# A change to a kernel

A Trainium2 kernel in raw Bass. Each change is traced through the code before it is run; then its result is given, and at the end why.

## The inputs

The reference program's inputs, by name, type and shape:

~~~text
x: float32 [128, 128, 128]
adj: float32 [128, 128, 128]
nodemask: float32 [128, 128]
L0_gnn_W1: float32 [5, 128, 256]
L0_gnn_b1: float32 [5, 256]
L0_gnn_W2: float32 [5, 256, 128]
L0_gnn_b2: float32 [5, 128]
L0_gnn_fusion_w: float32 [5]
L1_gnn_Wq: float32 [128, 128]
L1_gnn_Wk: float32 [128, 128]
L1_gnn_Wv: float32 [128, 128]
L1_gnn_Wo: float32 [128, 128]
L1_gnn_bo: float32 [128]
L2_gnn_W: float32 [128, 128]
L2_gnn_b: float32 [128]
L3_gnn_weight: float32 [5, 128, 128]
L3_gnn_w_ih: float32 [384, 128]
L3_gnn_w_hh: float32 [384, 128]
L3_gnn_b_ih: float32 [384]
L3_gnn_b_hh: float32 [384]
~~~

## The kernel

This version passes the check below. Parts that the changes do not touch are left out, as marked.

~~~python
from contextlib import ExitStack
import concourse.bass as bass
from concourse import mybir
F32 = mybir.dt.float32
F32R = mybir.dt.float32r
ALU = mybir.AluOpType
ACT = mybir.ActivationFunctionType
AX_X = mybir.AxisListType.X
P = 128
GB = 4
NG = 2
W = GB * P
HEADS, DH = 8, 16
NN, NS = 25, 32
GROUPS = [list(range(25)), [0, 1, 2, 3, 4, 5, 6, 7, 8], [0, 9, 10, 11, 12, 13, 14],
          [6, 7, 8, 12, 13, 14], [3, 4, 5, 9, 10, 11]]
NK = len(GROUPS)
PAIR = GB * NG
SLOT = [sum(len(nodes) for nodes in GROUPS[1:c]) for c in range(NK + 1)]
NM = SLOT[NK]
NC = NN + NM
RUNS = [[(0, 1, NN, NN, 0)], [(0, 1, 9, 9, 0)], [(0, 1, 1, 1, 9), (9, 1, 6, 6, 10)], [(6, 2, 6, 3, 16)], [(3, 2, 6, 3, 22)]]
LAYERS = 5
LN_EPS, ADJ_EPS = 1e-5, 1e-6
SCALE = float(DH) ** -0.5
BANKS = 4
PAIRS = GB // 2
PER = dict(
# ... lines 29 to 37 left out
PER_GRU = dict(
    a_bin=1, nm3=1, x3=1, x3t_mm=1, h_first=1, h_mm=LAYERS - 1, h_tok=LAYERS - 1,
# ... lines 40 to 43 left out
LAG = 3
MERGE = dict(
# ... lines 46 to 54 left out
def attention_steps(half):
    at = (1, half)
    out = [(*at, "te", 0), (*at, "x1_t", 0), (*at, "qkv", 0)]
    for w in range(PAIRS):
        out += [(*at, "s", w)]
        for kind, j in (("max", 0), ("max", 1), ("t", 0), ("max", 2), ("t", 1), ("p", 0), ("max", 3), ("t", 2), ("p", 1),
                        ("t", 3), ("p", 2), ("p", 3)):
            out += [(*at, kind, BANKS * w + j)]
        out += [(*at, "a", w)]
    return out + [(*at, "u", 0), (*at, "u", 1), (*at, "n", 0), (*at, "n", 1), (*at, "on", 0), (*at, "wo", 0)]
def first_third_steps(half):
    end, last, pair = (1 - half, 1 - half), (2 - half, 1 - half), (0, 0)
    second = [(*last, "x2_t", 0), (*last, "l2_t", 0), (*last, "l2_agg", 0), (*end, "adj_t", 0), (*end, "l0_add", 0)]
    if half == 0:
        return [(*pair, "l0_deg", 0), (*last, "x2", 0), *second, (*pair, "l0_dinv", 0), (*pair, "l0_mask", 0), (*pair, "l0_row", 0),
                (*pair, "l0_turn", 0), (*pair, "l0_col", 0), (*pair, "l0_nat", 0), (*end, "x1", 0),
                (*pair, "l0_nat2", 0), (*pair, "l0_y", 0), (*pair, "l0_hid", 0), (*pair, "l0_hid", 1)]
    return [(*pair, "l0_z", 0), (*pair, "l0_zt", 0), (*pair, "l0_out", 0), (*last, "x2", 0), (*pair, "l0_fuse", 0),
            *second, (*end, "x1", 0)]
def gated_steps(half):
# ... lines 75 to 77 left out
    for n, (lag, g, layer) in enumerate(slots):
        def step(kind):
            return lag, g, kind, layer
        if n == 0:
# ... lines 82 to 90 left out
        else:
            out += [step("in"), (*other, "end", 0), (*new, "bin", 0), (*new, "x3", 0), step("z"),
                    (*new, "begin", 0), (*other, "out", 0), step("he"), step("h_new")]
    return out
def body_steps(merge):
    out = []
    for half in range(NG):
        threads = dict(A=iter(attention_steps(half)), B=iter(first_third_steps(half)), R=iter(gated_steps(half)))
        out += [(thread, *next(threads[thread])) for thread in merge[half]]
        assert all(next(left, None) is None for left in threads.values())
    return out
BODY = {engine: body_steps(merge) for engine, merge in MERGE.items()}
SLOTS = [(g, k) for thread, _, g, kind, k in BODY["tensor"] if kind == "agg"]
BEFORE = {slot: SLOTS[n - 1] for n, slot in enumerate(SLOTS)}
LAG_OF = {(g, k): lag for thread, lag, g, kind, k in BODY["tensor"] if kind == "agg"}
def gnn_stack_kernel(nc, x, adj, nodemask, W1, b1, W2, b2, fusion_w, Wq, Wk, Wv, Wo, bo, L2W, L2b,
                     Wl, w_ih, w_hh, b_ih, b_hh, out):
    NB = x.shape[0]
    ITERS = NB // (GB * NG)
    with ExitStack() as ctx:
        def sb(name, shape, dt=F32):
            return ctx.enter_context(nc.sbuf_tensor(name, shape, dt))
        def sem(name):
            return ctx.enter_context(nc.semaphore(name))
        S = {name: sem(name) for name in PER}
        SG = {name: [sem(f"{name}_g{g}") for g in range(NG)] for name in PER_GRU}
# ... lines 117 to 124 left out
        adjr_in = [sem(f"adjr_in{g}") for g in range(NG)]
        out_done = [sem(f"out_done{g}") for g in range(NG)]
        def wait(eng, name, it, k):
            eng.wait_ge(S[name], it * PER[name] + k)
        def wait_g(eng, name, g, it, k):
            eng.wait_ge(SG[name][g], it * PER_GRU[name] + k)
        def wait_before(eng, name, it, g):
            if it + g > 0:
                wait(eng, name, it + g - 1, PER[name] // NG * (NG - g))
        def program(eng, engine, steps, begun=(), first=None):
            for kind in begun:
                assert (0, kind) in [(lag, kind) for _, lag, g, kind, k in BODY[engine]]
            for it in range(ITERS + LAG):
                for thread, lag, g, kind, k in BODY[engine]:
                    if 0 <= it - lag < ITERS and not (it == 0 and kind in begun) and (it, it - lag, g, kind) != first:
                        steps(it - lag, g, kind, k)
        ident = sb("ident", [P, P])
        ident_small = sb("ident_small", [P, NS])
        member = sb("member", [P, NK, NS])
        member_p = sb("member_p", [P, NK])
        member_x = sb("member_x", [P, NK, NS])
        block_p = sb("block_p", [P, GB])
        head_p = sb("head_p", [P, HEADS])
        slot_p = sb("slot_p", [P, 2])
        sel = sb("sel", [P, GB, NS])
        grp = sb("grp", [P, NK])
        same = sb("same", [P, NM])
        half_neg = sb("half_neg", [P, NG, NK])
        stage = sb("stage", [P, 18, P])
        wT = sb("wT", [P, 18, P])
        WQ, WK, WV, WO, WL2, WHH, WIH, WL, MASK, BIAS = 0, 1, 2, 3, 4, 5, 8, 11, 16, 17
        comp_hi = sb("comp_hi", [P, LAYERS, 3 * P], F32R)
        comp_lo = sb("comp_lo", [P, LAYERS, 3 * P], F32R)
        whh_hi = sb("whh_hi", [P, 3, P], F32R)
        whh_lo = sb("whh_lo", [P, 3, P], F32R)
# ... lines 160 to 205 left out
        y2 = [sb(f"y2_{g}", [P, GB, P]) for g in range(NG)]
# ... lines 207 to 228 left out
        a_r = sb("a_r", [P, GB, P])
        x3 = [sb(f"x3_{g}", [P, GB, P]) for g in range(NG)]
        a_bin = [sb(f"a_bin_{g}", [P, GB, P]) for g in range(NG)]
        hT = [sb(f"hT_{g}", [P, W]) for g in range(NG)]
        h_tok = [sb(f"h_tok_{g}", [P, GB, P]) for g in range(NG)]
        h_hi = [sb(f"h_hi_{g}", [P, W], F32R) for g in range(NG)]
        h_lo = [sb(f"h_lo_{g}", [P, W], F32R) for g in range(NG)]
        agg_hi = [sb(f"agg_hi_{g}", [P, W], F32R) for g in range(NG)]
        agg_lo = [sb(f"agg_lo_{g}", [P, W], F32R) for g in range(NG)]
        tr = [sb(f"tr_{g}", [P, W]) for g in range(NG)]
        tz = [sb(f"tz_{g}", [P, W]) for g in range(NG)]
        un = [sb(f"un_{g}", [P, W]) for g in range(NG)]
        nn = [sb(f"nn_{g}", [P, W]) for g in range(NG)]
        hd = [sb(f"hd_{g}", [P, W]) for g in range(NG)]
        y4 = [sb(f"y4_{g}", [P, GB, P]) for g in range(NG)]
        x4 = [sb(f"x4_{g}", [P, GB, P]) for g in range(NG)]
        stats4 = [sb(f"stats4_{g}", [P, GB, 6]) for g in range(NG)]
        mv4 = [sb(f"mv4_{g}", [P, GB, 2]) for g in range(NG)]
        ve4 = [sb(f"ve4_{g}", [P, GB]) for g in range(NG)]
        rs4 = [sb(f"rs4_{g}", [P, GB]) for g in range(NG)]
        nm3 = [sb(f"nm3_{g}", [P, GB]) for g in range(NG)]
        nm4 = [sb(f"nm4_{g}", [P, GB]) for g in range(NG)]
        def bank(name):
            return ctx.enter_context(nc.psum_tensor(name, [P, 512], F32))
        Q = [bank(f"Q{j}") for j in range(BANKS)]
        M2, RT, RA, RB = (bank(n) for n in ("M2", "RT", "RA", "RB"))
        LAST = (ITERS - 1, NG - 1)
        def parts(it, g, k):
            if (it, g) == LAST and k >= LAYERS - 2:
                n = k - (LAYERS - 2)
                return [(slice(0, W // 2), (RT, RA, RB), n), (slice(W // 2, W), (Q[1], Q[2], Q[3]), n + 1)]
            return [(slice(0, W), (RT, RA, RB), 0)]
        def graphs(c):
            return range(c.start // P, c.stop // P)
        def cols(t):
            return t[:, :, :].rearrange("p b d -> p (b d)")
        def group_cols(t, c):
            if c == 0:
                return t[:, 0:PAIR * NN].rearrange("p (b n) -> p b n", b=PAIR)
            return t[:, PAIR * NN:PAIR * NC].rearrange("p (b n) -> p b n", b=PAIR)[:, :, SLOT[c]:SLOT[c + 1]]
        def group_slots(c):
            return slice(0, NN) if c == 0 else slice(NN + SLOT[c], NN + SLOT[c + 1])
        def per_graph(v):
            return v.unsqueeze(2).broadcast_to([P, GB, P])
        xr = x.rearrange("b n d -> n b d")
        ar = adj.rearrange("b n m -> n b m")
        outr = out.rearrange("b n d -> n b d")
        SQUARE_DMAS = 5
        WEIGHT_DMAS = 1 + 1 + 1 + 1 + 2
        BIAS_DMAS = 4
        FIRST_DMAS = 3
        def load_packed_x(eng, g, it):
            b0 = it * (NG * GB) + g * GB
            for b in range(GB):
                eng.dma_start(xs[g][NS * b:NS * b + NS, :], x[b0 + b, 0:NS, :]).then_inc(xs_in, 16)
        def load_packed_adj(eng, g, it):
            b0 = it * (NG * GB) + g * GB
            for b in range(GB):
                eng.dma_start(adjc[NS * b:NS * b + NS, g, :], adj[b0 + b, 0:NS, 0:NS]).then_inc(small_in, 16)
        block = ctx.enter_context(nc.Block())
        @block.sync
        def _(sp):
# ... lines 291 to 298 left out
            for h in range(2):
                sp.dma_start(W2s[:, :, h, :], W2[:, h * P:(h + 1) * P, :].rearrange("g e d -> e g d")).then_inc(first_in, 16)
            for i, w in enumerate((Wq, Wk, Wv, Wo, L2W)):
                sp.dma_start(stage[:, i, :], w).then_inc(w_first, 16)
            sp.dma_start(stage[:, WHH:WHH + 3, :], w_hh.rearrange("(c p) d -> p c d", p=P)).then_inc(w_in, 16)
            sp.dma_start(stage[:, WIH:WIH + 3, :], w_ih.rearrange("(c p) d -> p c d", p=P)).then_inc(w_in, 16)
            sp.dma_start(stage[:, WL:WL + LAYERS, :], Wl.rearrange("l c d -> c l d")).then_inc(w_in, 16)
            sp.dma_start(stage[:, MASK, :], nodemask).then_inc(w_in, 16)
            sp.dma_start(bo_row[:, :], bo.partition_broadcast(P)).then_inc(w_in, 16)
            sp.dma_start(l2b_row[:, :], L2b.partition_broadcast(P)).then_inc(w_in, 16)
            def load_small(g, it):
                if it == 0:
                    return
                wait(sp, "y_mm", it - 1, 1)
                load_packed_adj(sp, g, it)
                load_packed_x(sp, g, it)
            def load(g, it):
                b0 = it * (NG * GB) + g * GB
                if g:
                    wait(sp, "adj_t", it, g)
                    wait(sp, "deg", it, g)
                elif it > 0:
                    wait(sp, "adj_t", it - 1, NG)
                    wait(sp, "deg", it - 1, NG)
                sp.dma_start(adjn[g][:, :, :], ar[:, b0:b0 + GB, :]).then_inc(adj_in[g], 16)
                if it > 0:
                    wait(sp, "x1", it - 1, g + 1)
                sp.dma_start(xin[g][:, :, :], xr[:, b0:b0 + GB, :]).then_inc(x_in[g], 16)
            def load_again(g, it):
                b0 = it * (NG * GB) + g * GB
                if it > 0:
                    wait_g(sp, "a_bin", g, it - 1, 1)
                sp.dma_start(adjr[g][:, :, :], ar[:, b0:b0 + GB, :]).then_inc(adjr_in[g], 16)
            def store(g, it):
                b0 = it * (NG * GB) + g * GB
                wait_g(sp, "x4", g, it, 2 if (it, g) == LAST else 1)
                sp.dma_start(outr[:, b0:b0 + GB, :], x4[g][:, :, :]).then_inc(out_done[g], 16)
            ORDER = [(0, 0, "small"), (0, 1, "small"), (3, 0, "store"), (2, 1, "again"), (0, 0, "load"),
# ... lines 337 to 352 left out
            for g in range(NG):
                sp.wait_ge(out_done[g], 16 * (ITERS + 1))
        @block.gpsimd
        def _(pool):
            n = [0]
            def after(ins):
                n[0] += 1
                ins.then_inc(w_pool, 1)
                pool.wait_ge(w_pool, n[0])
# ... lines 362 to 386 left out
            def above(m, v):
                return pool.tensor_scalar(v[:, :], m[:, :, 1], 1.0, LN_EPS, ALU.mult, ALU.add)
            def root(v, r):
                return pool.tensor_tensor(r[:, :], v[:, :], half_neg[:, 0, 0:GB], ALU.pow)
            def steps(it, g, kind, k):
                if kind == "l0_deg":
                    wait(pool, "l0_deg", it, 3)
                    pool.tensor_scalar(cols(deg0_z), cols(deg0), 0.0, None, ALU.is_equal).then_inc(S["l0_safe"], 1)
                    wait(pool, "l0_safe", it, 1)
                    pool.tensor_tensor(cols(deg0_s), cols(deg0), cols(deg0_z), ALU.add).then_inc(S["l0_safe"], 1)
                    wait(pool, "l0_safe", it, 2)
                    pool.tensor_tensor(cols(pow0), cols(deg0_s), cols(half_neg), ALU.pow).then_inc(S["l0_pow"], 1)
                elif kind == "l0_add":
                    wait(pool, "ln1", it, 2 * GB * (g + 1))
                    above(mv[g][0], ve[g][0]).then_inc(S["ln1_eps"], 1)
                    wait(pool, "ln1_eps", it, g + 1)
                    root(ve[g][0], rs[g][0]).then_inc(S["ln1_pow"], 1)
                elif kind == "adj_t":
                    wait(pool, "deg", it, g + 1)
                    pool.tensor_scalar(deg_z[g][:, :], deg[g][:, :], 0.0, None, ALU.is_equal).then_inc(S["deg_safe"], 1)
                    wait(pool, "deg_safe", it, 2 * g + 1)
                    pool.tensor_tensor(deg_s[g][:, :], deg[g][:, :], deg_z[g][:, :], ALU.add).then_inc(S["deg_safe"], 1)
                    wait(pool, "deg_safe", it, 2 * g + 2)
                    root(deg_s[g], deg_p[g]).then_inc(S["deg_pow"], 1)
                elif kind == "te":
                    wait(pool, "adj_t", it, g + 1)
                    pool.tensor_scalar(cols(adjTe[g]), cols(adjT[g]), 1.0, ADJ_EPS, ALU.mult, ALU.add).then_inc(S["adj_te"], 1)
                elif kind == "x1_t":
                    wait(pool, "x1", it, g + 1)
                    wait_before(pool, "y2", it, g)
                    pool.tensor_tensor(x1b[g][:, :, :], x1[g][:, :, :], bo_row[:, :].unsqueeze(1).broadcast_to([P, GB, P]), ALU.add)\
                        .then_inc(S["x1_b"], 1)
                elif kind == "wo":
                    wait(pool, "ln2", it, 2 * GB * (g + 1))
                    above(mv[g][1], ve[g][1]).then_inc(S["ln2_eps"], 1)
                    wait(pool, "ln2_eps", it, g + 1)
                    root(ve[g][1], rs[g][1]).then_inc(S["ln2_pow"], 1)
                elif kind == "l2_t":
                    wait(pool, "t_b", it, g + 1)
                    wait(pool, "dinv", it, g + 1)
                    pool.tensor_tensor(t_d[:, :, :], t_b[:, :, :], per_graph(dinv[g][:, :]), ALU.mult).then_inc(S["t_d"], 1)
                elif kind == "l2_agg":
                    wait(pool, "ln3", it, 2 * GB * (g + 1))
                    above(mv[g][2], ve[g][2]).then_inc(S["ln3_eps"], 1)
                    wait(pool, "ln3_eps", it, g + 1)
                    root(ve[g][2], rs[g][2]).then_inc(S["ln3_pow"], 1)
                elif kind == "begin" or (kind == "turn" and k):
                    for c, _, d in parts(it, g, k):
                        wait_g(pool, "h_hi", g, it, k + 1 + d)
                        pool.tensor_tensor(h_lo[g][:, c], hT[g][:, c], h_hi[g][:, c], ALU.subtract).then_inc(SG["h_lo"][g], 1)
                elif kind == "z":
                    for c, _, d in parts(it, g, k):
                        wait_g(pool, "n_act", g, it, k + 1 + d)
                        pool.tensor_tensor(hd[g][:, c], hT[g][:, c], nn[g][:, c], ALU.subtract).then_inc(SG["hd"][g], 1)
                elif kind == "end":
                    wait_g(pool, "ln4", g, it, 2 * GB)
                    above(mv4[g], ve4[g]).then_inc(SG["ln4_eps"][g], 1)
                    wait_g(pool, "ln4_eps", g, it, 1)
                    root(ve4[g], rs4[g]).then_inc(SG["ln4_pow"][g], 1)
            program(pool, "gpsimd", steps)
        @block.scalar
        def _(act):
            def normalise(o, y, r, n, graphs=GB):
                for b in range(graphs):
                    ins = act.activation(o[:, b, :], y[:, b, :], ACT.Identity, bias=n[:, b:b + 1], scale=r[:, b:b + 1])
                return ins
            load_packed_adj(act, 1, 0)
            for g in range(NG):
# ... lines 455 to 457 left out
            def steps(it, g, kind, k):
                n = GB * g + k
                if kind == "l0_y":
                    wait(act, "y_mm", it, 1)
                    act.activation(cols(y_t), M2[:, 0:PAIR * NC], ACT.Copy).then_inc(S["y_t"], 1)
                elif kind == "l0_hid":
                    if it == 0:
                        act.wait_ge(w_evac, 1)
                    wait(act, "w1_mm", it, k + 1)
                    for c in range(NK):
                        ins = act.activation(group_cols(hid_t[:, k, :], c), group_cols(RB if it + k == 0 else M2, c), ACT.Relu,
                                             bias=b1c[:, c, k:k + 1])
                    ins.then_inc(S["hid_t"], 1)
                elif kind == "l0_z":
                    if it == 0:
                        act.wait_ge(zeros_ready, 1)
                    wait(act, "z_mm", it, 1)
                    act.activation(z_t[:, 0, :, 0:NN], M2[:, 0:PAIR * NN].rearrange("p (b n) -> p b n", b=PAIR), ACT.Copy)
                    act.activation(z_t[:, 1, :, 0:NM], M2[:, PAIR * NN:PAIR * NC].rearrange("p (b n) -> p b n", b=PAIR), ACT.Copy)\
                        .then_inc(S["z_t"], 1)
                elif kind == "l0_zt":
                    wait(act, "zt_mm", it, 1)
                    act.activation(z_s[:, :, :, :].rearrange("p c g d -> p (c g d)"), M2[:, :], ACT.Copy).then_inc(S["z_s"], 1)
                elif kind == "l0_out":
                    if it == 0:
                        act.wait_ge(w_fuse, 1)
                    wait(act, "o_mm", it, 1)
                    for c in range(NK):
                        to = f_t[:, 0:PAIR, 0:NN] if c == 0 else o_r[:, :, SLOT[c]:SLOT[c + 1]]
                        ins = act.activation(to, group_cols(M2, c), ACT.Relu, bias=fusion_b2[:, c:c + 1], scale=fusion[:, c:c + 1])
                    ins.then_inc(S["o_relu"], 1)
                elif kind == "adj_t":
                    wait(act, "adjt_mm", it, g + 1)
                    act.activation(cols(adjT[g]), (RT if it + g == 0 else M2)[:, :], ACT.Copy).then_inc(S["adj_t"], 1)
                elif kind == "x1_t":
                    wait(act, "x1t_mm", it, g + 1)
                    act.activation(cols(xT[g]), Q[1][:, :], ACT.Copy).then_inc(S["x1_t"], 1)
                elif kind == "qkv":
                    wait(act, "k_mm", it, g + 1)
                    for i in range(2):
                        act.activation(km[g][:, :, i, :], Q[0][:, :].rearrange("p (b k) -> p b k", b=GB), ACT.Copy,
                                       scale=slot_p[:, i:i + 1]).then_inc(S["k_t"], 1)
                    wait(act, "q_mm", it, g + 1)
                    act.activation(cols(qT[g]), Q[2][:, :], ACT.Copy).then_inc(S["q_t"], 1)
                elif kind == "max":
                    wait(act, "s_neg", it, BANKS * PAIRS * g + k + 1)
# ... lines 504 to 507 left out
                elif kind == "a":
                    wait(act, "av_mm", it, PAIRS * g + k + 1)
                    act.activation(o_ts[:, k, :, :, :].rearrange("p a h q -> p (a h q)"), Q[0][:, :], ACT.Copy).then_inc(S["o_t"], 1)
                elif kind == "on":
                    wait(act, "ont_mm", it, g + 1)
                    act.activation(cols(on_ts), Q[3][:, :], ACT.Copy).then_inc(S["on_t"], 1)
                elif kind == "x2_t":
                    wait(act, "x2t_mm", it, g + 1)
                    act.activation(cols(x2T[g]), M2[:, :], ACT.Copy).then_inc(S["x2_t"], 1)
                elif kind == "begin":
                    if it + g == 0:
                        act.wait_ge(w_evac, 7)
                    wait_g(act, "x3t_mm", g, it, 1)
                    act.activation(hT[g][:, :], RT[:, :], ACT.Copy).then_inc(SG["h_first"][g], 1)
                    wait_g(act, "h_first", g, it, 1)
                    act.activation(h_hi[g][:, :], hT[g][:, :], ACT.Copy).then_inc(SG["h_hi"][g], 1)
                elif kind == "turn" and k:
                    for c, (T, _, _), d in parts(it, g, k):
                        wait_g(act, "h_mm", g, it, k + d)
                        act.activation(cols(h_tok[g])[:, c], T[:, c], ACT.Copy).then_inc(SG["h_tok"][g], 1)
                        wait_g(act, "h_new", g, it, k + parts(it, g, k - 1)[-1 if c.start else 0][2])
                        act.activation(h_hi[g][:, c], hT[g][:, c], ACT.Copy).then_inc(SG["h_hi"][g], 1)
                elif kind == "agg":
                    for c, (T, _, _), d in parts(it, g, k):
                        wait_g(act, "agg_mm", g, it, k + 1 + d)
                        act.activation(agg_hi[g][:, c], T[:, c], ACT.Copy).then_inc(SG["agg_hi"][g], 1)
                elif kind == "r":
                    for c, (_, A, _), d in parts(it, g, k):
                        wait_g(act, "r_mm", g, it, k + 1 + d)
                        act.activation(tr[g][:, c], A[:, c], ACT.Tanh, bias=b_rz[:, 0:1], scale=0.5).then_inc(SG["r_act"][g], 1)
                elif kind == "hn":
                    for c, (_, _, B), d in parts(it, g, k):
                        wait_g(act, "hn_mm", g, it, k + 1 + d)
                        act.activation(un[g][:, c], B[:, c], ACT.Identity, bias=b_hn[:, 0:1]).then_inc(SG["u_act"][g], 1)
                elif kind == "in":
                    for c, _, d in parts(it, g, k):
                        wait_g(act, "rw", g, it, k + 1 + d)
                        act.activation(nn[g][:, c], tr[g][:, c], ACT.Tanh, bias=bih[:, 2:3]).then_inc(SG["n_act"][g], 1)
                elif kind == "z":
                    for c, (_, _, B), d in parts(it, g, k):
                        wait_g(act, "zg_mm", g, it, k + 1 + d)
                        act.activation(tz[g][:, c], B[:, c], ACT.Tanh, bias=b_rz[:, 1:2], scale=0.5).then_inc(SG["z_act"][g], 1)
                elif kind == "out":
                    wait_g(act, "nm4", g, it, 1)
                    act.wait_ge(out_done[g], (it + 1) * 16)
                    normalise(x4[g], y4[g], rs4[g], nm4[g], GB // 2 if (it, g) == LAST else GB).then_inc(SG["x4"][g], 1)
                elif kind == "x3":
                    wait_g(act, "nm3", g, it, 1)
                    normalise(x3[g], y3[g], rs[g][2], nm3[g]).then_inc(SG["x3"][g], 1)
                elif kind == "l2_agg":
                    wait(act, "a_mm", it, g + 1)
                    wait(act, "dinv", it, g + 1)
                    if it + g > 0:
                        wait(act, "y3", it + g - 1, 2 - g)
                    for b in range(GB):
                        ins = act.activation(a_r[:, b, :], M2[:, b * P:(b + 1) * P], ACT.Relu, scale=dinv[g][:, b:b + 1])
                    ins.then_inc(S["a_relu"], 1)
            program(act, "scalar", steps)
        @block.vector
        def _(dve):
            n = [0]
            def after(ins):
                n[0] += 1
                ins.then_inc(w_prep, 1)
                dve.wait_ge(w_prep, n[0])
            L0_PREPARED = ("l0_deg", "l0_dinv", "l0_mask", "l0_row", "l0_turn", "l0_col", "l0_nat", "l0_nat2")
            def moments(y, st, m, mark, reach):
                for b in range(GB):
                    mark(dve.bn_stats(st[:, b, :], y[:, b, :]))
                for b in range(GB):
                    reach(b + 1)
                    mark(dve.bn_aggr(m[:, b, :], st[:, b, :]))
            def front_norm(it, g, j, y):
                name = f"ln{j}"
                moments(y, stats[j - 1], mv[g][j - 1], lambda ins: ins.then_inc(S[name], 1),
                        lambda k: wait(dve, name, it, 2 * GB * g + k))
            def last_norm(it, g):
                moments(y4[g], stats4[g], mv4[g], lambda ins: ins.then_inc(SG["ln4"][g], 1), lambda k: wait_g(dve, "ln4", g, it, k))
            def shift(o, m, r):
                return dve.scalar_tensor_tensor(o[:, :], m[:, :, 0], -1.0, r[:, :], ALU.mult, ALU.mult)
            def normalise(o, y, m, r, first=0):
                for b in range(first, GB):
                    ins = dve.tensor_scalar(o[:, b, :], y[:, b, :], m[:, b, 0:1], r[:, b:b + 1], ALU.subtract, ALU.mult)
                return ins
            def steps(it, g, kind, k):
                n = GB * g + k
# ... lines 594 to 637 left out
                    def add(c, run):
                        first, runs, step, m, at = RUNS[c][run]
                        o = f_t[:, 0:PAIR, first:first + runs * step].rearrange("p b (r n) -> p b r n", r=runs)[:, :, :, 0:m]
                        return dve.tensor_tensor(o, o, o_r[:, :, at:at + runs * m].rearrange("p b (r n) -> p b r n", r=runs), ALU.add)
# ... lines 642 to 663 left out
                elif kind == "x2":
                    wait(dve, "ln2_pow", it, g + 1)
                    normalise(x2[g], y2[g], mv[g][1], rs[g][1]).then_inc(S["x2"], 1)
                    wait(dve, "deg_pow", it, g + 1)
                    dve.scalar_tensor_tensor(dinv[g][:, :], deg[g][:, :], 0.0, deg_p[g][:, :], ALU.not_equal, ALU.mult)\
# ... lines 669 to 673 left out
                elif kind == "max":
                    wait(dve, "s_mm", it, PAIRS * g + k // BANKS + 1)
                    j = k % BANKS
                    dve.tensor_reduce(s_ng[:, j, :], Q[j][:, :].rearrange("p (c k) -> p c k", c=4), AX_X, ALU.max, negate=True)\
                        .then_inc(S["s_neg"], 1)
                    if it + g == 0 and k in (1, 2):
                        evacuate_product(2 + k)
                elif kind == "p":
# ... lines 682 to 697 left out
                elif kind == "wo":
                    wait(dve, "x1_b", it, g + 1)
                    wait(dve, "wo_mm", it, g + 1)
                    dve.tensor_tensor(cols(y2[g]), Q[0][:, :], cols(x1b[g]), ALU.add).then_inc(S["y2"], 1)
                    wait(dve, "y2", it, g + 1)
                    front_norm(it, g, 2, y2[g])
                elif kind == "l2_t":
                    wait(dve, "t_mm", it, g + 1)
                    dve.tensor_tensor(t_b[:, :, :], M2[:, :].rearrange("p (b d) -> p b d", b=GB),
                                      l2b_row[:, :].unsqueeze(1).broadcast_to([P, GB, P]), ALU.add).then_inc(S["t_b"], 1)
                elif kind == "l2_agg":
                    wait(dve, "x2", it, g + 1)
                    wait(dve, "a_relu", it, g + 1)
                    dve.tensor_tensor(cols(y3[g]), cols(a_r), cols(x2[g]), ALU.add).then_inc(S["y3"], 1)
                    wait(dve, "y3", it, g + 1)
                    front_norm(it, g, 3, y3[g])
                elif kind == "bin":
                    dve.wait_ge(adjr_in[g], (it + 1) * 16)
                    dve.tensor_scalar(cols(a_bin[g]), cols(adjr[g]), 0.0, None, ALU.not_equal).then_inc(SG["a_bin"][g], 1)
                elif kind == "x3":
                    wait(dve, "ln3_pow", it, g + 1)
                    shift(nm3[g], mv[g][2], rs[g][2]).then_inc(SG["nm3"][g], 1)
                elif kind == "agg_lo":
                    for c, (T, _, _), d in parts(it, g, k):
                        wait_g(dve, "agg_hi", g, it, k + 1 + d)
                        dve.tensor_tensor(agg_lo[g][:, c], T[:, c], agg_hi[g][:, c], ALU.subtract).then_inc(SG["agg_t"][g], 1)
                elif kind == "hn":
                    for c, _, d in parts(it, g, k):
                        wait_g(dve, "r_act", g, it, k + 1 + d)
                        wait_g(dve, "u_act", g, it, k + 1 + d)
                        dve.scalar_tensor_tensor(un[g][:, c], tr[g][:, c], 1.0, un[g][:, c], ALU.add, ALU.mult).then_inc(SG["rv"][g], 1)
                elif kind == "in":
                    for c, (_, A, _), d in parts(it, g, k):
                        wait_g(dve, "rv", g, it, k + 1 + d)
                        wait_g(dve, "in_mm", g, it, k + 1 + d)
                        dve.tensor_tensor(tr[g][:, c], A[:, c], un[g][:, c], ALU.add).then_inc(SG["rw"][g], 1)
                elif kind == "he":
                    for c, _, d in parts(it, g, k):
                        wait_g(dve, "hd", g, it, k + 1 + d)
                        wait_g(dve, "z_act", g, it, k + 1 + d)
                        dve.scalar_tensor_tensor(hd[g][:, c], tz[g][:, c], 1.0, hd[g][:, c], ALU.add, ALU.mult).then_inc(SG["he"][g], 1)
                elif kind == "h_new":
                    for c, _, d in parts(it, g, k):
                        wait_g(dve, "he", g, it, k + 1 + d)
                        dve.scalar_tensor_tensor(hT[g][:, c], hd[g][:, c], 0.5, nn[g][:, c], ALU.mult, ALU.add).then_inc(SG["h_new"][g], 1)
                elif kind == "end":
                    for n, (c, (T, _, _), _) in enumerate(parts(it, g, LAYERS - 1)):
                        wait_g(dve, "f_mm", g, it, n + 1)
                        for b in graphs(c):
                            graph = it * (NG * GB) + g * GB + b
                            in_graph = wT[:, MASK, graph:graph + 1]
                            ins = dve.scalar_tensor_tensor(y4[g][:, b, :], T[:, b * P:(b + 1) * P], in_graph,
                                                           x3[g][:, b, :], ALU.mult, ALU.add)
                    ins.then_inc(SG["y4"][g], 1)
                    wait_g(dve, "y4", g, it, 1)
                    last_norm(it, g)
                elif kind == "out":
                    wait_g(dve, "ln4_pow", g, it, 1)
                    shift(nm4[g], mv4[g], rs4[g]).then_inc(SG["nm4"][g], 1)
                    if (it, g) == LAST:
                        dve.wait_ge(out_done[g], (it + 1) * 16)
                        normalise(x4[g], y4[g], mv4[g], rs4[g], GB // 2).then_inc(SG["x4"][g], 1)
            def evacuate_product(i):
                dve.wait_ge(w_mm, 7 + i)
                product = [RA, RB, RT, RA, RB][i][:, 0:3 * P]
                after(dve.tensor_copy(comp_hi[:, i, :], product))
                dve.tensor_tensor(comp_lo[:, i, :], product, comp_hi[:, i, :], ALU.subtract).then_inc(w_comp, 1)
            dve.wait_ge(consts_ready, 1)
            after(dve.tensor_reduce(ident_small[:, :], ident[:, :].rearrange("p (b n) -> p n b", b=GB), AX_X, ALU.add))
            steps(0, 0, "l0_deg", 0)
            after(dve.tensor_tensor(member_x[:, :, :], member[:, :, :],
                                    ident_small[:, :].unsqueeze(1).broadcast_to([P, NK, NS]), ALU.mult))
# ... lines 770 to 778 left out
            for kind in L0_PREPARED[1:-1]:
                steps(0, 0, kind, 0)
            dve.wait_ge(fw_in, 16)
            after(dve.tensor_reduce(fw_s[:, 0:1], fw[:, :], AX_X, ALU.max))
            dve.tensor_scalar(fwx[:, :], fw[:, :], fw_s[:, 0:1], None, ALU.subtract).then_inc(w_exp, 1)
            steps(0, 0, "l0_nat2", 0)
            dve.wait_ge(w_mm, 1)
            dve.tensor_copy(wT[:, BIAS, :], RA[:, 0:P]).then_inc(w_evac, 1)
# ... lines 787 to 808 left out
            after(dve.tensor_copy(whh_hi[:, :, :], wT[:, WHH:WHH + 3, :]))
            dve.tensor_tensor(whh_lo[:, :, :], wT[:, WHH:WHH + 3, :], whh_hi[:, :, :], ALU.subtract).then_inc(w_evac, 1)
            steps(0, 0, "x1", 0)
            for i in range(3):
# ... lines 813 to 815 left out
        def _(pe):
            def turn(o, i, rows=P):
                return pe.transpose(o, i, ident[0:rows, 0:rows])
            def turn_weights(first, end):
                pe.wait_ge(w_first, 16 * SQUARE_DMAS)
                if end > WHH:
                    pe.wait_ge(w_in, 16 * WEIGHT_DMAS)
                for i in range(first, end):
                    if i == 16:
                        pe.wait_ge(w_evac, 1)
                    ins = turn([*Q, RA][i // 4][:, (i % 4) * P:(i % 4 + 1) * P], stage[:, i, :])
                    if i % 4 == 3 or i == 16:
                        ins.then_inc(w_mm, 1)
            def multiply_weights(first, end):
                pe.wait_ge(w_evac, 6)
                for i in range(first, end):
                    if i == 2:
                        wait(pe, "adj_t", 0, 1)
                    if i > 2:
                        pe.wait_ge(w_comp, i - 2)
                    pe.matmul([RA, RB, RT, RA, RB][i][:, 0:3 * P], wT[:, WL + i, :], wT[:, WIH:WIH + 3, :].rearrange("p c f -> p (c f)"),
                              start=True, stop=True).then_inc(w_mm, 1)
            def keep_warm(n, o):
                for _ in range(n):
                    turn(o[:, 0:P], ident[:, :])
            def gate(o, l, c, w, g, last, cs, d, it=None):
# ... lines 842 to 847 left out
                for i, (weights, moving) in enumerate(pairs):
                    if last == "r_mm" and i == 3:
                        wait_g(pe, "agg_hi", g, it, l + 1 + d)
                    elif last == "r_mm" and i == 5:
                        wait_g(pe, "agg_t", g, it, l + 1 + d)
                    ins = pe.matmul(o[:, cs], weights, moving[:, cs], start=i == 0, stop=i == len(pairs) - 1)
                ins.then_inc(SG[last][g], 1)
            def slot_before(name, it, g, k):
                g2, k2 = BEFORE[g, k]
                back = LAG_OF[g2, k2] - LAG_OF[g, k] + (SLOTS.index((g, k)) == 0)
                if 0 <= it - back < ITERS:
                    wait_g(pe, name, g2, it - back, k2 + 1)
            def steps(it, g, kind, k):
# ... lines 861 to 932 left out
                elif kind == "qkv":
                    wait(pe, "x1_t", it, g + 1)
                    wait_before(pe, "y2", it, g)
                    pe.matmul(Q[0][:, :], wT[:, WK, :], cols(xT[g]), start=True, stop=True).then_inc(S["k_mm"], 1)
                    pe.matmul(Q[2][:, :], wT[:, WQ, :], cols(xT[g]), start=True, stop=True).then_inc(S["q_mm"], 1)
# ... lines 938 to 977 left out
                elif kind == "on":
                    wait(pe, "o_n", it, PAIRS * g + PAIRS)
                    for j in range(GB):
                        ins = turn(Q[3][:, j * P:(j + 1) * P], o_ns[:, j, :, :].rearrange("p h d -> p (h d)"))
                    ins.then_inc(S["ont_mm"], 1)
                elif kind == "wo":
# ... lines 984 to 987 left out
                elif kind == "x2_t":
                    wait(pe, "x2", it, g + 1)
                    if g == 0 and it + 1 < ITERS:
                        wait(pe, "o_relu", it + 1, 1)
                    for q in range(GB):
                        ins = turn(M2[:, q * P:(q + 1) * P], x2[g][:, q, :])
                    ins.then_inc(S["x2t_mm"], 1)
                elif kind == "l2_t":
# ... lines 996 to 999 left out
                elif kind == "l2_agg":
# ... lines 1001 to 1003 left out
                    ins.then_inc(S["a_mm"], 1)
                elif kind == "begin":
                    if (it, g) == LAST:
                        wait(pe, "a_relu", it, NG)
                        keep_warm(26, M2)
                    wait_g(pe, "x3", g, it, 1)
                    if it + g == 0:
                        pe.wait_ge(w_comp, LAYERS)
                    else:
                        wait_g(pe, "agg_t", 1 - g, it + g - 1, 3)
                    for q in range(GB):
                        ins = turn(RT[:, q * P:(q + 1) * P], x3[g][:, q, :])
                    ins.then_inc(SG["x3t_mm"][g], 1)
                elif kind == "turn" and k:
                    slot_before("agg_t", it, g, k)
                    if k == LAYERS - 2 and it + g > 0:
                        wait_g(pe, "y4", 1 - g, it + g - 1, 1)
                    for c, (T, _, _), d in parts(it, g, k):
                        wait_g(pe, "h_new", g, it, k + parts(it, g, k - 1)[-1 if c.start else 0][2])
                        for q in graphs(c):
                            ins = turn(T[:, q * P:(q + 1) * P], hT[g][:, q * P:(q + 1) * P])
                        ins.then_inc(SG["h_mm"][g], 1)
                elif kind == "agg":
                    src = x3[g] if k == 0 else h_tok[g]
                    for c, (T, _, _), d in parts(it, g, k):
                        if k == 0:
                            wait_g(pe, "a_bin", g, it, 1)
                            wait_g(pe, "h_first", g, it, 1)
                        else:
                            wait_g(pe, "h_tok", g, it, k + d)
                        for q in graphs(c):
                            ins = pe.matmul(T[:, q * P:(q + 1) * P], src[:, q, :], a_bin[g][:, q, :], start=True, stop=True)
                        ins.then_inc(SG["agg_mm"][g], 1)
                elif kind == "r":
                    slot_before("rw", it, g, k)
                    for c, (_, A, _), d in parts(it, g, k):
                        wait_g(pe, "h_hi", g, it, k + 1 + d)
                        wait_g(pe, "h_lo", g, it, k + 1 + d)
                        gate(A, k, 0, 0, g, "r_mm", c, d, it)
                elif kind == "hn":
                    slot_before("z_act", it, g, k)
                    for c, (_, _, B), d in parts(it, g, k):
                        gate(B, k, None, 2, g, "hn_mm", c, d)
                elif kind == "in":
                    for c, (_, A, _), d in parts(it, g, k):
                        wait_g(pe, "r_act", g, it, k + 1 + d)
                        gate(A, k, 2, None, g, "in_mm", c, d)
                elif kind == "z":
                    for c, (_, _, B), d in parts(it, g, k):
                        wait_g(pe, "u_act", g, it, k + 1 + d)
                        gate(B, k, 1, 1, g, "zg_mm", c, d)
                    if (it, g) == LAST and k >= LAYERS - 3:
                        keep_warm(50 if k == LAYERS - 3 else 17, M2)
                elif kind == "end":
                    if it + g < ITERS:
                        wait_g(pe, "agg_t", 1 - g, it + g, 3)
                    for c, (T, _, _), d in parts(it, g, LAYERS - 1):
                        wait_g(pe, "h_new", g, it, LAYERS + d)
                        for q in graphs(c):
                            ins = turn(T[:, q * P:(q + 1) * P], hT[g][:, q * P:(q + 1) * P])
                        ins.then_inc(SG["f_mm"][g], 1)
            pe.wait_ge(consts_ready, 1)
            keep_warm(56, RT)
            pe.wait_ge(consts_ready, 2)
            steps(0, 0, "l0_nat2", 0)
            pe.wait_ge(bias_in, 16 * BIAS_DMAS)
            turn(RA[:, 0:P], stage[:, BIAS, :]).then_inc(w_mm, 1)
            keep_warm(4, RT)
            steps(0, 0, "l0_y", 0)
            keep_warm(5, RT)
            steps(0, 0, "l0_hid", 0)
            steps(0, 0, "l0_hid", 1)
            keep_warm(6, RT)
            turn_weights(0, 5)
            steps(0, 0, "l0_z", 0)
            turn_weights(5, 11)
            steps(0, 0, "l0_zt", 0)
            turn_weights(11, 17)
            steps(0, 0, "l0_out", 0)
            steps(0, 0, "adj_t", 0)
            keep_warm(20, RB)
            steps(0, 0, "l0_add", 0)
            multiply_weights(0, 3)
            keep_warm(24, Q[3])
            steps(0, 0, "x1_t", 0)
            keep_warm(5, Q[3])
            program(pe, "tensor", steps, ("l0_nat2", "l0_y", "l0_hid", "l0_z", "l0_zt", "l0_out", "adj_t", "l0_add"), (1, 0, 0, "x1_t"))
_INS = ['x', 'adj', 'nodemask', 'L0_gnn_W1', 'L0_gnn_b1', 'L0_gnn_W2', 'L0_gnn_b2', 'L0_gnn_fusion_w', 'L1_gnn_Wq',
        'L1_gnn_Wk', 'L1_gnn_Wv', 'L1_gnn_Wo', 'L1_gnn_bo', 'L2_gnn_W', 'L2_gnn_b', 'L3_gnn_weight', 'L3_gnn_w_ih',
        'L3_gnn_w_hh', 'L3_gnn_b_ih', 'L3_gnn_b_hh']
def kernel(**inputs):
# ... lines 1095 to 1100 left out
    for name in _INS:
        a = _np.ascontiguousarray(inputs[name])
        arrays[f"in_{name}_dram"] = a
        args.append(nc.dram_tensor(f"in_{name}_dram", a.shape, _mybir.dt.from_np(a.dtype), kind="ExternalInput").ap())
    args.append(nc.dram_tensor("out_0_dram", inputs["x"].shape, _mybir.dt.float32, kind="ExternalOutput").ap())
# ... lines 1106 to 1109 left out
~~~

## The check

Each version is built for the chip and then run in the instruction-level simulator with its race detector on. The run must end, and the outputs must be finite and agree with the reference within bounds. A version can fail by a data race, a semaphore race, a deadlock, NaN or inf, wrong values, a read of memory that it has not written, or a refusal by the build. The simulator fills memory that was never written with NaN and refuses most reads of bytes that still belong to an earlier tile.

## Change 1, to the kernel above

~~~diff
--- before.py
+++ after.py
@@ -134,10 +134,18 @@
         def program(eng, engine, steps, begun=(), first=None):
             for kind in begun:
                 assert (0, kind) in [(lag, kind) for _, lag, g, kind, k in BODY[engine]]
+            held = {}
             for it in range(ITERS + LAG):
                 for thread, lag, g, kind, k in BODY[engine]:
                     if 0 <= it - lag < ITERS and not (it == 0 and kind in begun) and (it, it - lag, g, kind) != first:
-                        steps(it - lag, g, kind, k)
+                        step = (it - lag, g, kind, k)
+                        if step in HELD.get(engine, {}):
+                            held.setdefault(HELD[engine][step], []).append(step)
+                            continue
+                        steps(*step)
+                        for late in held.pop(step, []):
+                            steps(*late)
+            assert not held, held
         ident = sb("ident", [P, P])
         ident_small = sb("ident_small", [P, NS])
         member = sb("member", [P, NK, NS])
@@ -253,11 +261,22 @@
         Q = [bank(f"Q{j}") for j in range(BANKS)]
         M2, RT, RA, RB = (bank(n) for n in ("M2", "RT", "RA", "RB"))
         LAST = (ITERS - 1, NG - 1)
+        NEAR_LAST = [(ITERS - 2, NG - 1), (ITERS - 1, NG - 2)]
+        HELD = dict(
+            vector={(*NEAR_LAST[0], "end", 0): (*LAST, "x3", 0),
+                    (*NEAR_LAST[1], "end", 0): (*LAST, "h_new", LAYERS - 3), (*NEAR_LAST[1], "out", 0): (*LAST, "agg_lo", LAYERS - 2)},
+            gpsimd={(*NEAR_LAST[1], "end", 0): (*LAST, "turn", LAYERS - 2)},
+            scalar={(*NEAR_LAST[1], "out", 0): (*LAST, "agg", LAYERS - 2)},
+        )
         def parts(it, g, k):
             if (it, g) == LAST and k >= LAYERS - 2:
                 n = k - (LAYERS - 2)
                 return [(slice(0, W // 2), (RT, RA, RB), n), (slice(W // 2, W), (Q[1], Q[2], Q[3]), n + 1)]
             return [(slice(0, W), (RT, RA, RB), 0)]
+        def final_parts(it, g):
+            if (it, g) in NEAR_LAST:
+                return [(slice(0, W), Q[0], 0)]
+            return [(c, banks[0], d) for c, banks, d in parts(it, g, LAYERS - 1)]
         def graphs(c):
             return range(c.start // P, c.stop // P)
         def cols(t):
@@ -430,11 +449,11 @@
                     above(mv[g][2], ve[g][2]).then_inc(S["ln3_eps"], 1)
                     wait(pool, "ln3_eps", it, g + 1)
                     root(ve[g][2], rs[g][2]).then_inc(S["ln3_pow"], 1)
-                elif kind == "begin" or (kind == "turn" and k):
+                elif (kind == "begin" and (it, g) != LAST) or (kind == "turn" and k):
                     for c, _, d in parts(it, g, k):
                         wait_g(pool, "h_hi", g, it, k + 1 + d)
                         pool.tensor_tensor(h_lo[g][:, c], hT[g][:, c], h_hi[g][:, c], ALU.subtract).then_inc(SG["h_lo"][g], 1)
-                elif kind == "z":
+                elif kind == "z" and not ((it, g) == LAST and k >= LAYERS - 2):
                     for c, _, d in parts(it, g, k):
                         wait_g(pool, "n_act", g, it, k + 1 + d)
                         pool.tensor_tensor(hd[g][:, c], hT[g][:, c], nn[g][:, c], ALU.subtract).then_inc(SG["hd"][g], 1)
@@ -518,9 +537,12 @@
                     if it + g == 0:
                         act.wait_ge(w_evac, 7)
                     wait_g(act, "x3t_mm", g, it, 1)
-                    act.activation(hT[g][:, :], RT[:, :], ACT.Copy).then_inc(SG["h_first"][g], 1)
-                    wait_g(act, "h_first", g, it, 1)
-                    act.activation(h_hi[g][:, :], hT[g][:, :], ACT.Copy).then_inc(SG["h_hi"][g], 1)
+                    if (it, g) == LAST:
+                        act.activation(h_hi[g][:, :], RT[:, :], ACT.Copy).then_inc(SG["h_hi"][g], 1)
+                    else:
+                        act.activation(hT[g][:, :], RT[:, :], ACT.Copy).then_inc(SG["h_first"][g], 1)
+                        wait_g(act, "h_first", g, it, 1)
+                        act.activation(h_hi[g][:, :], hT[g][:, :], ACT.Copy).then_inc(SG["h_hi"][g], 1)
                 elif kind == "turn" and k:
                     for c, (T, _, _), d in parts(it, g, k):
                         wait_g(act, "h_mm", g, it, k + d)
@@ -529,6 +551,8 @@
                         act.activation(h_hi[g][:, c], hT[g][:, c], ACT.Copy).then_inc(SG["h_hi"][g], 1)
                 elif kind == "agg":
                     for c, (T, _, _), d in parts(it, g, k):
+                        if (it, g, k) == (*LAST, 0):
+                            T = Q[1]
                         wait_g(act, "agg_mm", g, it, k + 1 + d)
                         act.activation(agg_hi[g][:, c], T[:, c], ACT.Copy).then_inc(SG["agg_hi"][g], 1)
                 elif kind == "r":
@@ -553,6 +577,8 @@
                     normalise(x4[g], y4[g], rs4[g], nm4[g], GB // 2 if (it, g) == LAST else GB).then_inc(SG["x4"][g], 1)
                 elif kind == "x3":
                     wait_g(act, "nm3", g, it, 1)
+                    if it > 0:
+                        wait_g(act, "y4", g, it - 1, 1)
                     normalise(x3[g], y3[g], rs[g][2], nm3[g]).then_inc(SG["x3"][g], 1)
                 elif kind == "l2_agg":
                     wait(act, "a_mm", it, g + 1)
@@ -717,6 +743,12 @@
                 elif kind == "x3":
                     wait(dve, "ln3_pow", it, g + 1)
                     shift(nm3[g], mv[g][2], rs[g][2]).then_inc(SG["nm3"][g], 1)
+                elif kind == "agg_lo" and (it, g, k) == (*LAST, 0):
+                    wait_g(dve, "h_hi", g, it, 1)
+                    dve.tensor_tensor(h_lo[g][:, :], RT[:, :], h_hi[g][:, :], ALU.subtract).then_inc(SG["h_lo"][g], 1)
+                    dve.tensor_copy(hT[g][:, :], RT[:, :]).then_inc(SG["h_first"][g], 1)
+                    wait_g(dve, "agg_hi", g, it, 1)
+                    dve.tensor_tensor(agg_lo[g][:, :], Q[1][:, :], agg_hi[g][:, :], ALU.subtract).then_inc(SG["agg_t"][g], 1)
                 elif kind == "agg_lo":
                     for c, (T, _, _), d in parts(it, g, k):
                         wait_g(dve, "agg_hi", g, it, k + 1 + d)
@@ -732,6 +764,10 @@
                         wait_g(dve, "in_mm", g, it, k + 1 + d)
                         dve.tensor_tensor(tr[g][:, c], A[:, c], un[g][:, c], ALU.add).then_inc(SG["rw"][g], 1)
                 elif kind == "he":
+                    if (it, g) == LAST and k >= LAYERS - 2:
+                        for c, _, d in parts(it, g, k):
+                            wait_g(dve, "n_act", g, it, k + 1 + d)
+                            dve.tensor_tensor(hd[g][:, c], hT[g][:, c], nn[g][:, c], ALU.subtract).then_inc(SG["hd"][g], 1)
                     for c, _, d in parts(it, g, k):
                         wait_g(dve, "hd", g, it, k + 1 + d)
                         wait_g(dve, "z_act", g, it, k + 1 + d)
@@ -741,7 +777,7 @@
                         wait_g(dve, "he", g, it, k + 1 + d)
                         dve.scalar_tensor_tensor(hT[g][:, c], hd[g][:, c], 0.5, nn[g][:, c], ALU.mult, ALU.add).then_inc(SG["h_new"][g], 1)
                 elif kind == "end":
-                    for n, (c, (T, _, _), _) in enumerate(parts(it, g, LAYERS - 1)):
+                    for n, (c, T, _) in enumerate(final_parts(it, g)):
                         wait_g(dve, "f_mm", g, it, n + 1)
                         for b in graphs(c):
                             graph = it * (NG * GB) + g * GB + b
@@ -1016,7 +1052,7 @@
                     ins.then_inc(SG["x3t_mm"][g], 1)
                 elif kind == "turn" and k:
                     slot_before("agg_t", it, g, k)
-                    if k == LAYERS - 2 and it + g > 0:
+                    if k == LAYERS - 2 and it + g > 0 and (it, g) != LAST:
                         wait_g(pe, "y4", 1 - g, it + g - 1, 1)
                     for c, (T, _, _), d in parts(it, g, k):
                         wait_g(pe, "h_new", g, it, k + parts(it, g, k - 1)[-1 if c.start else 0][2])
@@ -1026,7 +1062,11 @@
                 elif kind == "agg":
                     src = x3[g] if k == 0 else h_tok[g]
                     for c, (T, _, _), d in parts(it, g, k):
-                        if k == 0:
+                        if (it, g, k) == (*LAST, 0):
+                            T = Q[1]
+                            wait_g(pe, "a_bin", g, it, 1)
+                            wait(pe, "y2", it, NG)
+                        elif k == 0:
                             wait_g(pe, "a_bin", g, it, 1)
                             wait_g(pe, "h_first", g, it, 1)
                         else:
@@ -1055,9 +1095,13 @@
                     if (it, g) == LAST and k >= LAYERS - 3:
                         keep_warm(50 if k == LAYERS - 3 else 17, M2)
                 elif kind == "end":
-                    if it + g < ITERS:
+                    if (it, g) == NEAR_LAST[0]:
+                        wait(pe, "y2", ITERS - 1, NG)
+                    elif (it, g) == NEAR_LAST[1]:
+                        wait_g(pe, "y4", 1 - g, it - 1, 1)
+                    elif it + g < ITERS:
                         wait_g(pe, "agg_t", 1 - g, it + g, 3)
-                    for c, (T, _, _), d in parts(it, g, LAYERS - 1):
+                    for c, T, d in final_parts(it, g):
                         wait_g(pe, "h_new", g, it, LAYERS + d)
                         for q in graphs(c):
                             ins = turn(T[:, q * P:(q + 1) * P], hT[g][:, q * P:(q + 1) * P])
~~~

### Trace

1. The hunks in order.
   - `program`: steps named in `HELD` are set aside and run after a named later step.
   - `NEAR_LAST`, `HELD`, `final_parts`: the ends of (ITERS-2,1) and (ITERS-1,0) use `Q[0]` instead of RT.
   - gpsimd: no `h_lo` at LAST's begin, no `hd` for LAST with k ≥ 3.
   - scalar: LAST's begin writes only `h_hi[1]` from RT; agg of layer 0 reads `Q[1]`; `x3` gains a `y4` wait.
   - vector: LAST's layer-0 agg_lo writes `h_lo`, `hT` and `agg_lo`; `he` writes `hd` for k ≥ 3; `end` walks `final_parts`.
   - tensor: LAST's turn 3 loses the `y4` wait; agg 0 goes to `Q[1]` under a `y2` wait; the two near-last ends get new waits.

   Names below: Y=(ITERS-2,1), X=(ITERS-1,0), L=LAST; X2 is X at layer 2.

2. Order of the gated steps. Part of `gated_steps` is left out, but its last branch gives in, other end, new bin, new x3, z, new begin, other out, he, h_new. The begin wait `agg_t, 1 - g, it + g - 1, 3` puts begin L in slot X2, beside end Y. Half 1 then runs L0, X3, L1, X4, L2, with end X in slot L2. L3, L4 and end L follow at loop ITERS+2, lag 3. The last loop index is ITERS+LAG-1 = ITERS+2, so those steps are visited.

3. Is every held step released? On vector, end Y waits for x3 L, two places later. End X waits for h_new L2, later in the same slot, and out X for agg_lo L3. On gpsimd, end X waits for turn L3, and on scalar out X waits for agg L3. Layer 3 cannot begin before h_new L2, which follows end X in the list. Each key is met after its held step, so `assert not held` holds. `HELD` is bound before any block function calls `program`.

4. Y's bank. PE end Y has `wait(pe, "y2", ITERS - 1, NG)`. That add reads `Q[0]` for L's attention, at loop ITERS half 1, while end Y runs at loop ITERS+1. No attention remains after that (lag 1 would give it=ITERS), so no new user of `Q[0]` appears and the wait is satisfiable. End X reuses `Q[0]` behind `wait_g(pe, "y4", 1 - g, it - 1, 1)`, which is Y's y4, incremented on the last of DVE's reads. `parts` for L uses only Q[1] to Q[3]. This closes.

5. End Y after x3 L on DVE: does x3[1] get overwritten under it? Scalar x3 L writes `x3[1]`, which DVE end Y reads. Formerly nm3 implied the order; now the new line `wait_g(act, "y4", g, it - 1, 1)` does. For earlier iterations DVE's end precedes its x3, so that wait adds no cycle. bin L also now precedes end Y and writes `a_bin[1]`; its last readers, PE's agg of Y4, come before zg_mm Y4, z_act, he and h_new Y4, and DVE has passed those. Ordered.

6. Does that move make a cycle? ACT x3 L needs y4 Y, which needs DVE x3 L (ln3_pow) and PE f_mm Y. PE end Y stands before z X2 and begin L, so PE does not depend on ACT x3 L first. Pool end Y waits for ln4 Y, now behind DVE x3 L, which waits for ln3_pow from pool's `l2_agg` of L. If gpsimd's list put l2_agg after end Y, the three would lock. `MERGE` is left out. In the printed threads l2_agg is the fifth B step of half 0, with a long tail behind it, while end lies in R's last slot. The possibility stays open, without support.

7. LAST's begin. ACT waits x3t_mm and writes `h_hi` from RT. DVE at agg_lo L0 waits `h_hi`, then reads RT for `h_lo` and `hT`: the ACT and DVE reads of RT are serial. The old h_hi, h_lo and hT readers on PE, end Y's transposes included, precede x3t_mm on PE, where matmuls complete in program order. Operands are legal: one PSUM input per instruction, and F32R outputs as `agg_lo` already has.

8. Who reads the new `hT`? No one waits L's `h_first` now. Pool's hd at L0 waits n_act, which follows rw, a later DVE instruction on a strict FIFO queue. PE turn L1 waits h_new L0. Both follow the copy.

9. RT's next writer is turn X3, whose `slot_before("agg_t", ...)` gives L0: both lags are 2, so back is 0 and the wait is for L0's agg_t. DVE increments it after the RT reads and after waiting for ACT's `h_hi`. RT is free by then.

10. `Q[1]` at L0. PE waits a_bin and y2 of the last attention, behind which all its Q work lies (wo after on after o_n). PE had x3 L from begin. ACT agg reads `Q[1]` after agg_mm, DVE after agg_hi. The next write of `Q[1]` is turn L3's second half, after h_new L2. The PE gate's r waits h_hi and h_lo, and DVE supplies h_lo before it waits for agg_hi, so no cycle forms there.

11. Turn L3 without the y4 wait: end X is no longer in RT, so only L2's and X4's readers matter, and those precede h_new L2. For RA and RB, rw L2 and z_act L2 feed h_new L2. Safe.

12. `hd` on DVE. Counts: L3 has d=0,1, giving 4 and 5; L4 has d=1,2, giving 6 and 7. Increments match the waits `k + 1 + d`. Pool's third increment was waited for by he L2 before DVE's fourth. The read of `hT` follows h_new of the layer before through h_mm, the gates and n_act, so the same-engine read has a semaphore chain, as the Trainium skill on VectorE demands. n_act of both parts needs only DVE's in, already issued.

13. `h_lo` and `h_first` changing engine: pool's Y4 increment was consumed by PE before begin L, and pool's L1 increment needs h_hi L1, after h_new L0. No wait can be met by the wrong increment.

14. Held chain of X. DVE end X needs f_mm X; PE end X precedes z L2 and needs h_new X4 and y4 Y. Pool end X runs after its turn L3, whose h_hi ACT gives before agg L3. ACT out X, after agg L3, waits nm4; DVE out X follows agg_lo L3, which needs only agg_hi from that same agg L3. Pool's ln4_pow X is then available. No cycle. SP's store of X merely comes later.

15. LAST's own end: `final_parts` gives (RT,1) and (Q[1],2), the h_new waits are 6 and 7, and f_mm is 1 and 2 by enumerate. Unchanged from before.

16. Weighing. No fault appears in the printed lines. The riskiest new access is DVE's late read of `x3[1]` in end Y against ACT's overwrite, closed by the `y4` wait in scalar's x3. The remaining risk is a deadlock through the unseen merge order on gpsimd. The forecast is a pass.

Verdict before the run: it passes the check (chance of passing: 85 in 100).

### Result

The version passed the check.

## Why change 1 passed

A near version failed with a data race:

~~~text
PsumBankConflict: PSUM bank conflict (core 0): DVE READ(RT) and the earlier Activation READ(RT) both use PSUM bank 5, partitions 0-31, and nothing orders them: the earlier instruction is Activation instruction #3073 and engine DVE is only synchronized with Activation instructions through #3072.
Prior Instruction I-7340 : ACT Activation wait:S[x3t_mm_g1]>=16 out=[dt.float32r@h_hi_1_set:[[512, 128], [1, 512]]] in=[dt.float32@RT_set:[[512, 128], [1, 512]], 0, 1, 0] func=ActivationFunctionType.Copy  update:S[h_hi_g1]++1
[cut]
~~~

From that version to this one:

~~~diff
--- before.py
+++ after.py
@@ -552,4 +552,6 @@
                 elif kind == "agg":
                     for c, (T, _, _), d in parts(it, g, k):
+                        if (it, g, k) == (*LAST, 0):
+                            T = Q[1]
                         wait_g(act, "agg_mm", g, it, k + 1 + d)
                         act.activation(agg_hi[g][:, c], T[:, c], ACT.Copy).then_inc(SG["agg_hi"][g], 1)
@@ -743,11 +745,9 @@
                     shift(nm3[g], mv[g][2], rs[g][2]).then_inc(SG["nm3"][g], 1)
                 elif kind == "agg_lo" and (it, g, k) == (*LAST, 0):
-                    wait_g(dve, "x3t_mm", g, it, 1)
+                    wait_g(dve, "h_hi", g, it, 1)
+                    dve.tensor_tensor(h_lo[g][:, :], RT[:, :], h_hi[g][:, :], ALU.subtract).then_inc(SG["h_lo"][g], 1)
                     dve.tensor_copy(hT[g][:, :], RT[:, :]).then_inc(SG["h_first"][g], 1)
-                    wait_g(dve, "h_first", g, it, 1)
-                    wait_g(dve, "h_hi", g, it, 1)
-                    dve.tensor_tensor(h_lo[g][:, :], hT[g][:, :], h_hi[g][:, :], ALU.subtract).then_inc(SG["h_lo"][g], 1)
                     wait_g(dve, "agg_hi", g, it, 1)
-                    dve.tensor_tensor(agg_lo[g][:, :], RT[:, :], agg_hi[g][:, :], ALU.subtract).then_inc(SG["agg_t"][g], 1)
+                    dve.tensor_tensor(agg_lo[g][:, :], Q[1][:, :], agg_hi[g][:, :], ALU.subtract).then_inc(SG["agg_t"][g], 1)
                 elif kind == "agg_lo":
                     for c, (T, _, _), d in parts(it, g, k):
@@ -1063,8 +1063,11 @@
                     src = x3[g] if k == 0 else h_tok[g]
                     for c, (T, _, _), d in parts(it, g, k):
-                        if k == 0:
+                        if (it, g, k) == (*LAST, 0):
+                            T = Q[1]
+                            wait_g(pe, "a_bin", g, it, 1)
+                            wait(pe, "y2", it, NG)
+                        elif k == 0:
                             wait_g(pe, "a_bin", g, it, 1)
                             wait_g(pe, "h_first", g, it, 1)
-                            wait_g(pe, "h_hi", g, it, 1)
                         else:
                             wait_g(pe, "h_tok", g, it, k + d)
~~~

The place most easily broken is the layer-0 start of LAST, where two engines now read RT. ACT runs `act.activation(h_hi[g][:, :], RT[:, :], ACT.Copy)`, and DVE reads RT for `h_lo` and for `hT`. `wait_g(dve, "h_hi", g, it, 1)`, placed before both DVE reads, keeps them apart: ACT's increment comes with completion of its read.

The near version put only `wait_g(dve, "x3t_mm", g, it, 1)` before `dve.tensor_copy(hT[g][:, :], RT[:, :])`; its `h_hi` wait came after that copy. ACT's I-7340 starts on the same `x3t_mm_g1` count, so nothing ordered the two. The message says so: DVE is synchronized through Activation instruction #3072, and the read is #3073. The cut message does not print the DVE instruction, but in the near version's branch that tensor_copy is the only DVE read of RT that stands before the `h_hi` wait.

The deciding rule is in the message and also in the Trainium skill's PSUM page: two engines on one bank and quadrant must be ordered, reads against reads included. On trn2 such a pair, when the two accesses overlap in time, raises `PSUM_COLLISION`; this pair on a chip is not run.

Before the change, ACT alone read RT at begin, making `hT` from RT and `h_hi` from `hT`.

Layer 0's aggregate moves to `Q[1]`, ordered by `wait(pe, "y2", it, NG)`, `agg_mm` and `agg_hi`.

The trace in hindsight. The forecast was right. Step 7 decided it: it named the shared RT reads and the `h_hi` wait that makes them serial, which is the fault of the near version. Recounted: `hd` waits 4 and 5, then 6 and 7; `h_new` 6 and 7 for LAST's end, from 3 + 2 + 2 increments; loops ITERS+1 for end Y and ITERS+2 for the last layers. Steps 2, 3, 5, 9 and 14 rest on the partly left-out `gated_steps`. Step 6 left open a gpsimd lock through the unseen `MERGE`; the pass settles it for the build checked. Step 16 ranked `x3[1]` as the riskiest access and did not rank RT, though step 7 had closed RT.

To carry over. When a change lets a second engine read a PSUM bank that another engine also reads, check that a wait on the first reader's completion stands before the second read; a shared wait on the producing matmul or transpose does not order the two.
